# A change to a kernel

A Trainium2 kernel in Tile. Each change is traced through the code before it is run; then its result is given, and at the end why.

## The inputs

From the reference program:

~~~python
kernel_name = 'mk_decoder_preln_d2_seqx_r8_f4d27d'
~~~

The reference program's inputs, by name, type and shape:

~~~text
x: float32 [128, 64, 128]
ctx_1024: float32 [128, 64, 128]
itok_BxS_0_7: int32 [128, 64]
itok_BxS_0_4092: int32 [128, 64]
mask_Bx1xSxS2_ff0: float32 [128, 1, 64, 64]
L0_attn_norm1_w: float32 [128]
L0_attn_W_in: float32 [128, 548]
L0_attn_conv_w: float32 [288, 3]
L0_attn_conv_b: float32 [288]
L0_attn_dt_bias: float32 [4]
L0_attn_A_log: float32 [4]
L0_attn_D: float32 [4]
L0_attn_norm_gate_w: float32 [256]
L0_attn_W_out: float32 [256, 128]
L0_attn_norm2_w: float32 [128]
L0_attn_mlp_w1: float32 [128, 512]
L0_attn_mlp_b1: float32 [512]
L0_attn_mlp_w2: float32 [512, 128]
L0_attn_mlp_b2: float32 [128]
L0_xattn_Wqj: float32 [128, 128]
L0_xattn_Wkj: float32 [128, 128]
L0_xattn_Wvj: float32 [128, 128]
L0_xattn_Wqi: float32 [128, 128]
L0_xattn_Wki: float32 [128, 128]
L0_xattn_Wvi: float32 [128, 128]
L0_xattn_Wout: float32 [128, 128]
L0_xattn_gain: float32 []
L0_xattn_council_weights: float32 [2]
L0_ffn_W1: float32 [512, 128]
L0_ffn_b1: float32 [512]
L0_ffn_W2: float32 [128, 512]
L0_ffn_b2: float32 [128]
L1_attn_Wqkv_w: float32 [384, 128]
L1_attn_Wqkv_b: float32 [384]
L1_attn_conv_w: float32 [128, 128, 3]
L1_attn_conv_b: float32 [128]
L1_attn_out_w: float32 [128, 128]
L1_attn_out_b: float32 [128]
L1_xattn_wq: float32 [128, 16, 8]
L1_xattn_wk: float32 [128, 16, 8]
L1_xattn_wv: float32 [128, 16, 8]
L1_xattn_wo: float32 [16, 8, 128]
L1_ffn_gate_W: float32 [128, 8]
L1_ffn_W1: float32 [8, 128, 256]
L1_ffn_b1: float32 [8, 256]
L1_ffn_W2: float32 [8, 256, 128]
L1_ffn_b2: float32 [8, 128]
~~~

## The kernel

This version passes the check below. Parts that the changes do not touch are left out, as marked.

~~~python
import math
from contextlib import ExitStack, contextmanager
import numpy as np
import concourse.bass as bass
import concourse.tile as tile
from concourse import mybir
from concourse._compat import with_exitstack
F32 = mybir.dt.float32
BF16 = mybir.dt.bfloat16
I32 = mybir.dt.int32
AF = mybir.ActivationFunctionType
ALU = mybir.AluOpType
AX = mybir.AxisListType
PSUM = bass.MemoryType.PSUM
P = 128
S = 64
C = 4
B = 8
GT = C * P
NEG = -1.0e30
MAGIC = 12582912.0
E = 8
_CONST = {}
def _constants():
    p = np.arange(P)
    parts = []
    def put(name, a):
        a = np.asarray(a, np.float32)
        at = sum(x.shape[1] for x in parts)
        _CONST[name] = slice(at, at + a.shape[1])
        parts.append(a)
    put("ident", np.eye(P))
    put("causal", np.where(np.arange(S)[None, :] <= (p % S)[:, None], 0.0, NEG))
    head = p // 8
    qgroup = (head >> 3) * 2 + ((head >> 1) & 1)
    kgroup = ((head >> 2) & 1) * 2 + (head & 1)
    put("mq", (qgroup[:, None] == np.arange(4)[None, :]) / math.sqrt(8.0))
    put("mk", kgroup[:, None] == np.arange(4)[None, :])
    put("parity", (p // S)[:, None] == (np.arange(16) & 1)[None, :])
    put("iota", np.broadcast_to(np.arange(S), (P, S)))
    put("rel", np.broadcast_to(np.arange(5), (P, 5)))
    put("rank", np.broadcast_to(E - np.arange(E), (P, E)))
    put("nhalf", np.full((P, C), -0.5))
    put("ones", np.ones((P, P)))
    return np.concatenate(parts, axis=1).astype(np.float32)
_CONSTANTS = _constants()
@with_exitstack
def tile_decoder(ctx: ExitStack, tc: tile.TileContext, w: dict, const: bass.AP, out: bass.AP, layers: int = 3):
    nc = tc.nc
    V, A, G, T = nc.vector, nc.scalar, nc.gpsimd, nc.tensor
    n_seq = w["x"].shape[0]
    NG = n_seq // B
    NC = NG * C
    assert n_seq % B == 0 and NC <= P
    cpool = ctx.enter_context(tc.tile_pool(name="cpool", bufs=1))
    small = ctx.enter_context(tc.tile_pool(name="small", bufs=3))
    psum = ctx.enter_context(tc.tile_pool(name="psum", bufs=1, space=PSUM))
    dram = ctx.enter_context(tc.tile_pool(name="dram", bufs=1, space=bass.MemoryType.DRAM))
    BANKS = {"a": 3, "b": 3, "c": 2}
    PIPELINE = {"u": 2, "fT": 6, "qm": 3, "km": 2, "sco": 5, "pT": 2, "o": 2, "sel": 2, "r2": 2, "r2T": 2, "ctxT": 5}
    BUFS = {}
    counter = [0]
    pools = {}
    @contextmanager
    def layer_pools(name, side, bufs=2):
        with ExitStack() as scope:
            mp = scope.enter_context(tc.tile_pool(name=f"{name}_w", bufs=1, side=side))
            pools["work"] = scope.enter_context(tc.tile_pool(name=f"{name}_t", bufs=bufs, side=side))
            yield mp
    def bank(tag, dtype=F32):
        counter[0] += 1
        return psum.tile([P, 512], dtype, tag=tag, bufs=BANKS[tag], name=f"ps{tag}{counter[0]}")
    def mm(o, lhsT, rhs, start=True, stop=True):
        T.matmul(o, lhsT=lhsT, rhs=rhs, start=start, stop=stop)
    def evac(i, o, src):
        if i % 2:
            A.copy(o, src)
        else:
            V.tensor_copy(o, src)
    def sm(shape, name, bufs=None):
        counter[0] += 1
        return small.tile(shape, F32, tag=name, name=f"{name}_{counter[0]}", bufs=bufs)
    def wk(shape, name, dtype=F32, bufs=None):
        counter[0] += 1
        return pools["work"].tile(shape, dtype, tag=name, name=f"{name}_{counter[0]}", bufs=bufs)
    xf = w["x"].rearrange("b s d -> (b s) d")
    of = out.rearrange("b s d -> (b s) d")
    cf = w["ctx_1024"].rearrange("b s d -> (b s) d")
    def tokens(ap, g):
        return ap[g * GT : (g + 1) * GT, :].rearrange("(c p) d -> p c d", p=P)
    cst = cpool.tile([P, const.shape[1]], F32, tag="cst", name="cst")
    nc.sync.dma_start(cst, const)
    k = {name: cst[:, at] for name, at in _CONST.items()}
    ident = k["ident"]
    identb = cpool.tile([P, P], BF16, tag="identb", name="identb")
    V.tensor_copy(identb, ident)
    xs = []
    for g in range(NG):
        xg = cpool.tile([P, C, P], F32, tag=f"x{g}", name=f"x{g}")
        nc.sync.dma_start(xg, tokens(xf, g))
        xs.append(xg)
    ctxT = [None] * NG
    rows = [
        ("norm1_w", w["L0_attn_norm1_w"]),
        ("norm2_w", w["L0_attn_norm2_w"]),
        ("gate_w", w["L0_attn_norm_gate_w"]),
        ("conv_b", w["L0_attn_conv_b"][0:256]),
        ("mlp_b1", w["L0_attn_mlp_b1"]),
        ("qkv_b", w["L1_attn_Wqkv_b"]),
        ("conv1_b", w["L1_attn_conv_b"]),
        ("moe_b1", w["L1_ffn_b1"].rearrange("e h -> (e h)")),
    ]
    n_rows = sum(v.shape[0] // P for _, v in rows)
    vrow = cpool.tile([n_rows, P], F32, tag="vrow", name="vrow")
    vec = {}
    at = 0
    vcol = cpool.tile([P, n_rows], F32, tag="vcol", name="vcol")
    for name, v in rows:
        r = v.shape[0] // P
        nc.sync.dma_start(vrow[at : at + r, :], v.rearrange("(r p) -> r p", p=P))
        vec[name] = vcol[:, at : at + r]
        at += r
    pv = bank("a")
    T.transpose(pv[:, :n_rows], vrow, ident[:n_rows, :n_rows])
    V.tensor_copy(vcol, pv[:, :n_rows])
    def broadcast(pool, name, ap, n):
        t = pool.tile([P, n], F32, tag=f"bc_{name}", name=f"bc_{name}")
        nc.sync.dma_start(t, ap.partition_broadcast(P))
        return t
    def load(name, shape, ap, pool):
        t = pool.tile(shape, F32, tag=name, name=name)
        nc.sync.dma_start(t, ap)
        return t
    def in_turns(stages):
        running = [[start, i, 0, 0, None] for i, (_, _, start, _, _) in enumerate(stages)]
        while running:
            r = min(running)
            _, i, n, j, unit = r
            function, units, start, distance, pieces = stages[i]
            unit = function(n) if unit is None else unit
            if next(unit, running) is running:
                n, j, unit = n + 1, -1, None
            if n == units:
                running.remove(r)
            else:
                j += 1
                r[:] = start + distance * (n + j / pieces), i, n, j, unit
    def rsqrt(o, src, mul, eps):
        t = sm([P, C], "rsq")
        G.tensor_scalar(t, src, mul, eps, ALU.mult, ALU.add)
        G.tensor_tensor(o, t, k["nhalf"], ALU.pow)
    def moments(X):
        mv = sm([P, C, 2], "mv")
        st = sm([P, C, 6], "st")
        for c in range(C):
            V.bn_stats(st[:, c, :], X[:, c, :])
            V.bn_aggr(mv[:, c, :], st[:, c, :])
        return mv
    def layernorm(X):
        mv = moments(X)
        rstd = sm([P, C], "rstd")
        rsqrt(rstd, mv[:, :, 1], 1.0, 1e-5)
        u = wk([P, C, P], "u", bufs=BUFS.get("u"))
        for c in range(C):
            V.tensor_scalar(u[:, c, :], X[:, c, :], mv[:, c, 0:1], rstd[:, c : c + 1], ALU.subtract, ALU.mult)
        return u
    def transposed(X, name, i=0, tag="a"):
        pt = bank(tag)
        for c in range(C):
            T.transpose(pt[:, c * P : (c + 1) * P], X[:, c, :], ident)
        o = wk([P, GT], name, bufs=BUFS.get(name))
        evac(i, o, pt)
        return o
    def weight_T(o, src, n, i=0):
        pt = bank("a")
        for r in range(n):
            T.transpose(pt[:, r * P : (r + 1) * P], src[:, r, :], ident)
        evac(i, o, pt[:, : n * P].rearrange("p (r d) -> p r d", d=P))
    def mamba():
        with layer_pools("mamba", "left") as mp:
            def mt(shape, name):
                return mp.tile(shape, F32, tag=name, name=name)
# ... lines 183 to 191 left out
            for i in range(2):
                rows, of = slice(32 * i, 32 * i + 16), slice(256 + 16 * i, 272 + 16 * i)
                V.tensor_copy(wbc[:, rows], win[:, 512 + 16 * i : 528 + 16 * i])
                nc.sync.dma_start(tbc[rows, :], w["L0_attn_conv_w"][of, :])
                nc.sync.dma_start(bcb[rows, :], w["L0_attn_conv_b"][of].unsqueeze(1))
            wout = load("wout", [P, 2, P], w["L0_attn_W_out"].rearrange("(b p) d -> p b d", p=P), mp)
            for b in range(2):
# ... lines 199 to 212 left out
            steps = dram.tile([NC * 4, P], F32, tag="steps", name="steps")
            nega = mt([P, 4], "nega")
            A.activation(nega, alog, AF.Exp)
            V.tensor_scalar(nega, nega, -1.0, None, ALU.mult)
            V.tensor_copy(eye4, ident.unsqueeze(1).to_broadcast([P, 4, P]))
            NB = 4 if NG % 4 == 0 else 1
            hT, mvs, r1s, dts = {}, {}, {}, {}
            def prepare(n):
                M = NB * C
                dt = wk([P, M, 4], "dt", bufs=3)
                for i in range(NB):
                    g = n * NB + i
                    X = xs[g]
# ... lines 226 to 239 left out
                    for c in range(C):
                        V.tensor_scalar(
                            h[:, c, :], X[:, c, :], mv[:, c, 0:1], rs[:, c : c + 1], ALU.subtract, ALU.mult
                        )
                    yield
                    pt = bank("a")
                    for c in range(C):
                        T.transpose(pt[:, c * P : (c + 1) * P], h[:, c, :], ident)
                    ht = wk([P, GT], "hT", bufs=2 * NB + 1)
                    A.copy(ht, pt)
# ... lines 250 to 252 left out
                    V.tensor_tensor(
                        dt[:, i * C : (i + 1) * C, :],
                        pd[:, : C * 4].rearrange("p (c h) -> p c h", h=4),
                        dtb.unsqueeze(1).to_broadcast([P, C, 4]),
                        ALU.add,
                    )
# ... lines 259 to 261 left out
                A.activation(e1, dt, AF.Abs)
                A.activation(e1, e1, AF.Exp, scale=-1.0)
                wp = wk([P, M, 4], "wp")
                V.tensor_scalar(wp, e1, 1.0, None, ALU.add)
# ... lines 266 to 268 left out
                V.tensor_scalar(fix, wp, -1.0, None, ALU.add)
                V.tensor_tensor(fix, e1, fix, ALU.subtract)
                V.reciprocal(wp, wp)
                V.tensor_tensor(fix, fix, wp, ALU.mult)
                V.tensor_tensor(lw, lw, fix, ALU.add)
                V.tensor_scalar(dt, dt, 0.0, None, ALU.max)
                V.tensor_tensor(dt, dt, lw, ALU.add)
                a = wk([P, M, 4], "a")
                V.tensor_tensor(a, dt, nega.unsqueeze(1).to_broadcast([P, M, 4]), ALU.mult)
                A.activation(a, a, AF.Exp)
                pt = bank("a")
                T.transpose(pt[: M * 4, 0:P], a.rearrange("p n h -> p (n h)"), ident)
                rows = wk([P, P], "arows")
                V.tensor_copy(rows[: M * 4], pt[: M * 4, 0:P])
                V.memset(rows[: M * 4].rearrange("p (b s) -> p b s", s=S)[:, :, 0:1], 0.0)
                nc.sync.dma_start(steps[n * M * 4 : (n + 1) * M * 4, :], rows[: M * 4])
            def conv(o, y, raw, n, tap, bias):
                r3 = raw.rearrange("p (b s) -> p b s", s=S)
                y3 = y.rearrange("p (b s) -> p b s", s=S)
                A.activation(y[:n], raw[:n], AF.Identity, scale=tap[:, 2:3], bias=bias)
                for t, d in ((1, 1), (0, 2)):
                    V.scalar_tensor_tensor(
                        y3[:n, :, d:S], r3[:n, :, 0 : S - d], tap[:, t : t + 1], y3[:n, :, d:S], ALU.mult, ALU.add
                    )
                for p0, p1, at in o:
                    A.activation(at, y[p0:p1], AF.Silu)
            parts, rows_of = {}, {}
            def scan(da, c):
                V.tensor_tensor_scan(
                    da[:, c, :], da[:, c, :], eye4.rearrange("p h t -> p (h t)"), 0.0, ALU.mult, ALU.add
                )
# ... lines 300 to 329 left out
            def recur(g):
# ... lines 331 to 378 left out
                X = xs[g]
# ... lines 380 to 421 left out
    def pointers(mp):
        def nat(key):
            t = wk([P, P], "natw", bufs=2)
            nc.sync.dma_start(t, w[f"L0_xattn_{key}"])
            return t
# ... lines 427 to 436 left out
        woT = mp.tile([P, 1, P], F32, tag="woT", name="woT")
        weight_T(woT, nat("Wout").unsqueeze(1), 1)
        wqk = mp.tile([P, 2, P], F32, tag="wqk", name="wqk")
        wvo = mp.tile([P, 2, P], F32, tag="wvo", name="wvo")
# ... lines 441 to 446 left out
        pi = mp.tile([NC, P], I32, tag="pi", name="pi")
        nc.sync.dma_start(pi, w["itok_BxS_0_4092"].rearrange("(c b) s -> c (b s)", b=2))
        pf = mp.tile([NC, P], F32, tag="pf", name="pf")
# ... lines 450 to 452 left out
        idx = mp.tile([P, 3, NC], F32, tag="idx", name="idx")
# ... lines 454 to 457 left out
        def group(g):
# ... lines 459 to 477 left out
            for half in range(2):
                pvo = bank("b")
                for j in range(4):
                    b = half * 4 + j
                    for i in range(2):
                        mm(
                            pvo[i * S : (i + 1) * S, j * P : (j + 1) * P],
                            ctxT[g][:, b * S : (b + 1) * S],
                            wvo[:, i, :],
                        )
# ... lines 488 to 490 left out
            for n in range(3):
                V.tensor_tensor(
                    hot[:, n],
                    k["iota"].unsqueeze(1).to_broadcast([P, C, S]),
                    idx[:, n, g * C : (g + 1) * C].unsqueeze(2).to_broadcast([P, C, S]),
                    ALU.is_equal,
                )
            rid = sm([P, C], "rid")
            pick = wk([P, C, S], "pick")
            V.tensor_tensor(pick, idg, hot[:, 0], ALU.mult)
            V.tensor_reduce(rid, pick, AX.X, ALU.add)
            yield
            uT = transposed(layernorm(xs[g]), "fT", 1)
            yield
            psc = bank("c")
            for b in range(B):
                mm(
                    psc[(b % 2) * S : (b % 2) * S + S, (b // 2) * P : (b // 2) * P + P],
                    uT[:, b * S : (b + 1) * S],
                    kT[:, b].rearrange("p i s -> p (i s)"),
                )
            s3 = sm([P, 3, 2, C], "s3")
            sc4 = psc.rearrange("p (c i s) -> p c i s", c=C, i=2)
            for n in range(3):
                sel = wk([P, 2, C, S], "sel", bufs=BUFS["sel"])
                V.tensor_tensor(
                    sel,
                    sc4.rearrange("p c i s -> p i c s"),
                    hot[:, n].unsqueeze(1).to_broadcast([P, 2, C, S]),
                    ALU.mult,
                )
                V.tensor_reduce(s3[:, n], sel, AX.X, ALU.add)
            yield
            rel, v1, v2 = (s3[:, n, 0, :] for n in range(3))
            cand = sm([P, 6, C], "cand")
            msk = sm([P, 6, C], "msk")
            dif = sm([P, C], "dif")
            V.tensor_tensor(cand[:, 0], v1, v2, ALU.add)
            V.tensor_tensor(cand[:, 1], v1, v2, ALU.max)
            V.tensor_scalar(cand[:, 2], v1, -1.0, None, ALU.mult)
            V.tensor_tensor(cand[:, 3], cand[:, 2], v2, ALU.max)
            V.tensor_tensor(dif, v1, v2, ALU.subtract)
            V.scalar_tensor_tensor(cand[:, 4], dif, -1.0, dif, ALU.mult, ALU.max)
            V.tensor_copy(cand[:, 5], rel)
            V.tensor_tensor(
                msk[:, 0:5],
                rid.unsqueeze(1).to_broadcast([P, 5, C]),
                k["rel"].unsqueeze(2).to_broadcast([P, 5, C]),
                ALU.is_equal,
            )
            V.tensor_reduce(msk[:, 5], msk[:, 0:5].rearrange("p r c -> p c r"), AX.X, ALU.add)
            V.tensor_scalar(msk[:, 5], msk[:, 5], -1.0, 1.0, ALU.mult, ALU.add)
            V.tensor_tensor(cand, cand, msk, ALU.mult)
            V.tensor_reduce(s3[:, 0, 0, :], cand.rearrange("p r c -> p c r"), AX.X, ALU.add)
            yield
            by = s3.rearrange("p n i c -> p (i c) n")
            m3 = sm([P, 2 * C], "m3")
            V.tensor_reduce(m3, by, AX.X, ALU.max)
            s3f = s3.rearrange("p n i c -> p n (i c)")
            V.tensor_tensor(s3f, s3f, m3.unsqueeze(1).to_broadcast([P, 3, 2 * C]), ALU.subtract)
            A.activation(s3f, s3f, AF.Exp)
            V.tensor_reduce(m3, by, AX.X, ALU.add)
            V.reciprocal(m3, m3)
            V.tensor_tensor(s3f, s3f, m3.unsqueeze(1).to_broadcast([P, 3, 2 * C]), ALU.mult)
            yield
            att = wk([P, C, 2, S], "att")
            tmp = [att, wk([P, C, 2, S], "att1"), wk([P, C, 2, S], "att2")]
            for i in range(2):
                for n in range(3):
                    (G if n == 1 else V).tensor_tensor(
                        tmp[n][:, :, i, :],
                        hot[:, n],
                        s3[:, n, i, :].unsqueeze(2).to_broadcast([P, C, S]),
                        ALU.mult,
                    )
            G.tensor_tensor(att, att, tmp[1], ALU.add)
            G.tensor_tensor(att, att, tmp[2], ALU.add)
            yield
            aT = transposed(att.rearrange("p c i s -> p c (i s)"), "fT", 1, "b")
            po = bank("c")
            for b in range(B):
# ... lines 572 to 576 left out
            V.tensor_tensor(xs[g], xs[g], po.rearrange("p (c d) -> p c d", c=C), ALU.add)
        return group
    def ternary(mp):
        b1 = broadcast(mp, "ffn_b1", w["L0_ffn_b1"], 512)
        b2 = broadcast(mp, "ffn_b2", w["L0_ffn_b2"], P)
        def ternary_weight(name, nat):
            tot = sm([P, 1], "wtot")
            V.tensor_reduce(tot, nat, AX.XY, ALU.add, apply_absolute_value=True)
            pw = bank("a")
            mm(pw[:, 0:1], k["ones"], tot)
            ws = mp.tile([P, 1], F32, tag=f"ws{name}", name=f"ws{name}")
            V.tensor_scalar(ws, pw[:, 0:1], 1.0 / 65536.0, 1e-5, ALU.mult, ALU.max)
            rw = sm([P, 1], "rw")
            V.reciprocal(rw, ws)
            V.tensor_scalar(nat, nat, rw, MAGIC, ALU.mult, ALU.add)
            V.tensor_scalar(nat, nat, -MAGIC, 1.0, ALU.add, ALU.min)
            q = wk([P, 4, P], "r", BF16)
            V.tensor_scalar(q, nat, -1.0, None, ALU.max)
            pt = bank("b", BF16)
            for r in range(4):
                T.transpose(pt[:, r * P : (r + 1) * P], q[:, r, :], identb)
            qT = mp.tile([P, 4, P], BF16, tag=f"qT{name}", name=f"qT{name}")
            V.tensor_copy(qT, pt.rearrange("p (r d) -> p r d", d=P))
            V.tensor_scalar(ws, ws, 1.0 / 127.0, None, ALU.mult)
            return qT, ws
        def natural(ap):
            t = wk([P, 4, P], "sco", bufs=BUFS["sco"])
            nc.sync.dma_start(t, ap)
            return t
        q1, ws1 = ternary_weight("1", natural(w["L0_ffn_W1"].rearrange("(b p) d -> p b d", p=P)))
        q2, ws2 = ternary_weight("2", natural(w["L0_ffn_W2"].rearrange("d (b h) -> d b h", b=4)))
        def scales(mx, ws):
            V.tensor_scalar(mx, mx, 1e-5, None, ALU.max)
            inv = sm([P, C], "inv")
            V.reciprocal(inv, mx)
            V.tensor_scalar(inv, inv, 127.0, None, ALU.mult)
            back = sm([P, C], "back")
            V.tensor_scalar(back, mx, ws, None, ALU.mult)
            return inv, back
        def group(g):
            u = layernorm(xs[g])
            yield
            mx = sm([P, C], "mx")
            V.tensor_reduce(mx, u, AX.X, ALU.max, apply_absolute_value=True)
            inv, back = scales(mx, ws1)
            for c in range(C):
                V.tensor_scalar(u[:, c, :], u[:, c, :], inv[:, c : c + 1], MAGIC, ALU.mult, ALU.add)
# ... lines 624 to 639 left out
            yield
            mx2 = sm([P, C], "mx")
            V.tensor_reduce(mx2, h, AX.X, ALU.max, apply_absolute_value=True)
            inv2, back2 = scales(mx2, ws2)
            G.tensor_tensor(xs[g], xs[g], b2.unsqueeze(1).to_broadcast([P, C, P]), ALU.add)
            po = bank("c")
            for c in range(C):
                V.tensor_scalar(h[:, c, :], h[:, c, :], inv2[:, c : c + 1], MAGIC, ALU.mult, ALU.add)
                r2 = wk([P, 512], "r2", BF16, bufs=BUFS["r2"])
                V.tensor_scalar(r2, h[:, c, :], -MAGIC, None, ALU.add)
                pt = bank("b", BF16)
                for b in range(4):
                    T.transpose(pt[:, b * P : (b + 1) * P], r2[:, b * P : (b + 1) * P], identb)
                r2T = wk([P, 512], "r2T", BF16, bufs=BUFS["r2T"])
                A.copy(r2T, pt)
                for b in range(4):
                    mm(po[:, c * P : (c + 1) * P], r2T[:, b * P : (b + 1) * P], q2[:, b, :], b == 0, b == 3)
                yield
            for c in range(C):
                V.scalar_tensor_tensor(
                    xs[g][:, c, :],
                    po[:, c * P : (c + 1) * P],
                    back2[:, c : c + 1],
                    xs[g][:, c, :],
                    ALU.mult,
                    ALU.add,
                )
        return group
    def spread(o, src, scale, bias, engines):
        s3 = src.rearrange("p (b s) -> p b s", s=S)
        for i in range(4):
            if engines[i] == "a":
                A.activation(
                    o[:, :, i, :],
                    s3,
                    AF.Identity,
                    scale=scale[:, i : i + 1],
                    bias=0.0 if bias is None else bias[:, i : i + 1],
                )
            elif bias is None:
                V.tensor_scalar(o[:, :, i, :], s3, scale[:, i : i + 1], None, ALU.mult)
            else:
                V.tensor_scalar(o[:, :, i, :], s3, scale[:, i : i + 1], bias[:, i : i + 1], ALU.mult, ALU.add)
    def values(v9, srcT, wv):
        for half in range(2):
            pvv = bank("a")
            for j in range(4):
                b = half * 4 + j
                for i in range(2):
                    mm(pvv[i * S : (i + 1) * S, j * P : (j + 1) * P], srcT[:, b * S : (b + 1) * S], wv)
            V.tensor_tensor(
                v9[:, half * 4 : half * 4 + 4, :, 0:8],
                pvv.rearrange("p (b h d) -> p b h d", b=4, h=16),
                k["parity"].unsqueeze(1).unsqueeze(3).to_broadcast([P, 4, 16, 8]),
                ALU.mult,
            )
    def attend(qm, km, v9, mask):
        o = wk([P, C, 16, 8], "o", bufs=BUFS["o"])
        def weights(b):
            psc = bank("b")
            for gg in range(2):
                mm(
                    psc[:, gg * 256 : (gg + 1) * 256],
                    qm[:, b, 2 * gg : 2 * gg + 2, :].rearrange("p g q -> p (g q)"),
                    km[:, b].rearrange("p j s -> p (j s)"),
                )
            sco = wk([P, 8, S], "sco", bufs=BUFS["sco"])
            V.tensor_tensor(
                sco,
                psc.rearrange("p (h s) -> p h s", s=S),
                mask(b).unsqueeze(1).to_broadcast([P, 8, S]),
                ALU.add,
            )
            mx = sm([P, 8], "amx", bufs=6)
            V.tensor_reduce(mx, sco, AX.X, ALU.max)
            G.tensor_tensor(sco, sco, mx.unsqueeze(2).to_broadcast([P, 8, S]), ALU.subtract)
            A.activation(sco, sco, AF.Exp)
            return sco
        def means(b, sco, pav):
            ppt = bank("a")
            for i in range(4):
                T.transpose(
                    ppt[:, i * P : (i + 1) * P],
                    sco[:, 2 * i : 2 * i + 2, :].rearrange("p j s -> p (j s)"),
                    ident,
                )
            pT = wk([P, 512], "pT", bufs=BUFS["pT"])
            A.copy(pT, ppt)
            half = b % 2
            for i in range(4):
                for g2 in range(2):
                    n = i * 2 + g2
                    mm(
                        pav[half * S : (half + 1) * S, n * 18 : (n + 1) * 18],
                        pT[:, i * P + g2 * S : i * P + (g2 + 1) * S],
                        v9[:, b, 2 * n : 2 * n + 2, :].rearrange("p h d -> p (h d)"),
                    )
        ahead = 2
        ready = [weights(b) for b in range(ahead)]
        yield
        for b in range(B):
            if b + ahead < B:
                ready.append(weights(b + ahead))
            if b % 2 == 0:
                pav = bank("c")
            means(b, ready[b], pav)
            if b % 2:
                av = pav[:, 0:144].rearrange("p (h d) -> p h d", d=9)
                rs = sm([P, 16], "ars")
                V.reciprocal(rs, av[:, :, 8])
                V.tensor_tensor(
                    o[:, b // 2], av[:, :, 0:8], rs.unsqueeze(2).to_broadcast([P, 16, 8]), ALU.mult
                )
            yield
        return o.rearrange("p c h d -> p c (h d)")
    def value_tiles(mp, name, n):
        tiles = []
        for i in range(n):
            v9 = mp.tile([P, B, 16, 9], F32, tag=f"v9_{name}{i}", name=f"v9_{name}{i}")
            V.tensor_copy(v9[:, :, :, 8], k["parity"].unsqueeze(1).to_broadcast([P, B, 16]))
            tiles.append(v9)
        return tiles
    def causal(mp):
        def natural(shape, ap):
            t = wk(shape, "sco", bufs=BUFS["sco"])
            nc.sync.dma_start(t, ap)
            return t
        nat = natural([P, 3, P], w["L1_attn_Wqkv_w"].rearrange("(r p) d -> p r d", p=P))
        wqkv = mp.tile([P, 3, P], F32, tag="wqkv", name="wqkv")
        weight_T(wqkv, nat, 3)
        nat = natural([P, P, 3], w["L1_attn_conv_w"])
        wconv = mp.tile([P, 3, P], F32, tag="wconv", name="wconv")
        natk = wk([P, 3, P], "sco", bufs=BUFS["sco"])
        V.tensor_copy(natk, nat.rearrange("p i t -> p t i"))
        weight_T(wconv, natk, 3, 1)
        nat = natural([P, P], w["L1_attn_out_w"])
        wo = mp.tile([P, 1, P], F32, tag="wo", name="wo")
        weight_T(wo, nat.unsqueeze(1), 1)
        ob = broadcast(mp, "out_b", w["L1_attn_out_b"], P)
        bias = mp.tile([P, 3, 4], F32, tag="bias", name="bias")
        V.tensor_scalar(bias[:, 0], k["mq"], vec["qkv_b"][:, 0:1], None, ALU.mult)
        V.tensor_scalar(bias[:, 1], k["mk"], vec["qkv_b"][:, 1:2], None, ALU.mult)
        V.tensor_scalar(bias[:, 2], k["mq"], vec["conv1_b"][:, 0:1], None, ALU.mult)
        v9s = value_tiles(mp, "a", 2)
        def group(g):
            uT = transposed(layernorm(xs[g]), "fT", 1)
            yield
            G.tensor_tensor(xs[g], xs[g], ob.unsqueeze(1).to_broadcast([P, C, P]), ALU.add)
            qm = wk([P, B, 4, S], "qm", bufs=BUFS["qm"])
            pq = bank("a")
            mm(pq, wqkv[:, 0, :], uT)
            spread(qm, pq, k["mq"], bias[:, 0], "aavv")
            yield
            km = wk([P, B, 4, S], "km", bufs=BUFS["km"])
            pk = bank("a")
            mm(pk, wqkv[:, 1, :], uT)
            spread(km, pk, k["mk"], bias[:, 1], "aavv")
            yield
            v9 = v9s[g % 2]
            values(v9, uT, wqkv[:, 2, :])
            yield
            def context(q):
                o = yield from attend(q, km, v9, lambda b: k["causal"])
                pt = bank("a")
                for c in range(C):
                    T.transpose(pt[:, c * P : (c + 1) * P], o[:, c, :], ident)
                oT = wk([P, GT], "fT", bufs=BUFS["fT"])
                V.tensor_scalar(oT, pt, vec["qkv_b"][:, 2:3], None, ALU.add)
                return oT
            oT = yield from context(qm)
            pq2 = bank("a")
            i3 = oT.rearrange("p (b s) -> p b s", s=S)
            o3 = pq2.rearrange("p (b s) -> p b s", s=S)
            mm(pq2, wconv[:, 1, :], oT, True, False)
            mm(o3[:, :, 1:S], wconv[:, 0, :], i3[:, :, 0 : S - 1], False, False)
            mm(o3[:, :, 0 : S - 1], wconv[:, 2, :], i3[:, :, 1:S], False, True)
            qm2 = wk([P, B, 4, S], "qm", bufs=BUFS["qm"])
            spread(qm2, pq2, k["mq"], bias[:, 2], "aavv")
            yield
            oT2 = yield from context(qm2)
            po = bank("a")
            for c in range(C):
                mm(po[:, c * P : (c + 1) * P], oT2[:, c * P : (c + 1) * P], wo[:, 0, :])
            V.tensor_tensor(xs[g], xs[g], po.rearrange("p (c d) -> p c d", c=C), ALU.add)
        return group
    def cross(mp):
        wq = load("x_wq", [P, P], w["L1_xattn_wq"].rearrange("h n d -> h (n d)"), mp)
        wkk = load("x_wk", [P, P], w["L1_xattn_wk"].rearrange("h n d -> h (n d)"), mp)
        wv = load("x_wv", [P, P], w["L1_xattn_wv"].rearrange("h n d -> h (n d)"), mp)
        wo = load("x_wo", [P, P], w["L1_xattn_wo"].rearrange("n d h -> (n d) h"), mp)
        v9s = value_tiles(mp, "x", 1)
        def group(g):
            mask = wk([P, B, S], "mask")
            for i in range(2):
                nc.sync.dma_start(
                    mask[i * S : (i + 1) * S],
                    w["mask_Bx1xSxS2_ff0"][g * B : (g + 1) * B].rearrange("b o q s -> q (b o) s"),
                )
            uT = transposed(layernorm(xs[g]), "fT", 1)
            yield
            qm = wk([P, B, 4, S], "qm", bufs=BUFS["qm"])
            pq = bank("a")
            mm(pq, wq, uT)
            spread(qm, pq, k["mq"], None, "aavv")
            yield
            km = wk([P, B, 4, S], "km", bufs=BUFS["km"])
            pk = bank("a")
            mm(pk, wkk, ctxT[g])
            spread(km, pk, k["mk"], None, "aavv")
            yield
            v9 = v9s[0]
            values(v9, ctxT[g], wv)
            yield
            o = yield from attend(qm, km, v9, lambda b: mask[:, b, :])
            oT = transposed(o, "fT")
            po = bank("a")
            for c in range(C):
                mm(po[:, c * P : (c + 1) * P], oT[:, c * P : (c + 1) * P], wo)
            V.tensor_tensor(xs[g], xs[g], po.rearrange("p (c d) -> p c d", c=C), ALU.add)
        return group
    def pipeline():
        BUFS.update(PIPELINE)
        with layer_pools("mid", "left", 1) as mp:
            stages = [stage(mp) for stage in (pointers, ternary, causal, cross)]
            pieces = (8, 9, 24, 13)
            in_turns([(stage, NG, i, 1, pieces[i]) for i, stage in enumerate(stages)])
        BUFS.clear()
    def experts():
        with layer_pools("moe", "right") as mp:
            gw = load("gate_W", [P, E], w["L1_ffn_gate_W"], mp)
            w1 = load("moe_w1", [P, E, 256], w["L1_ffn_W1"].rearrange("e d h -> d e h"), mp)
            w2 = load("moe_w2", [P, E, 2, P], w["L1_ffn_W2"].rearrange("e (b p) d -> p e b d", p=P), mp)
            b2 = load("moe_b2", [E, P], w["L1_ffn_b2"], mp)
            def over(ap):
                return ap.unsqueeze(2).to_broadcast([P, C, E])
            for g in range(NG):
                X = xs[g]
                u = layernorm(X)
                uT = transposed(u, "uT", 1)
                pl = bank("b")
# ... lines 880 to 883 left out
                m = sm([P, 3, C], "gm")
                V.tensor_reduce(m[:, 0], lg, AX.X, ALU.max)
                V.tensor_tensor(gates, lg, over(m[:, 0]), ALU.subtract)
                A.activation(gates, gates, AF.Exp)
                V.tensor_reduce(m[:, 0], gates, AX.X, ALU.add)
                V.reciprocal(m[:, 0], m[:, 0])
                V.tensor_tensor(gates, gates, over(m[:, 0]), ALU.mult)
                one = sm([P, 2, C, E], "one")
                top = sm([P, C], "top")
                for n in range(2):
                    V.tensor_reduce(m[:, n], gates, AX.X, ALU.max)
                    V.tensor_tensor(one[:, n], gates, over(m[:, n]), ALU.is_equal)
                    V.tensor_tensor(one[:, n], one[:, n], k["rank"].unsqueeze(1).to_broadcast([P, C, E]), ALU.mult)
                    V.tensor_reduce(top, one[:, n], AX.X, ALU.max)
                    V.tensor_tensor(one[:, n], one[:, n], over(top), ALU.is_equal)
                    if n == 0:
# ... lines 900 to 916 left out
                for c in range(C):
                    T.transpose(pt[:E, c * P : (c + 1) * P], cw[:, c, :], ident)
                cT = wk([E, GT], "cwT")
                V.tensor_copy(cT, pt[:E, :])
# ... lines 921 to 924 left out
                for e in range(E):
                    hid = wk([P, 2, GT], "ehid", bufs=3)
                    for b in range(2):
                        ph = bank("a")
                        mm(ph, w1[:, e, b * P : (b + 1) * P], uT)
                        A.activation(hid[:, b, :], ph, AF.Relu, bias=vec["moe_b1"][:, 2 * e + b : 2 * e + b + 1])
                    po = bank("c")
                    for c in range(C):
# ... lines 933 to 953 left out
def kernel(**inputs):
    import concourse.bacc as bacc
    from concourse.bass_utils import run_bass_kernel_spmd
    nc = bacc.Bacc("TRN2", target_bir_lowering=False, num_devices=1)
    arrays, w = {}, {}
    for name, a in inputs.items():
        a = np.ascontiguousarray(a)
        a = a.reshape(1) if a.ndim == 0 else a
        arrays[f"in_{name}"] = a
        w[name] = nc.dram_tensor(f"in_{name}", a.shape, mybir.dt.from_np(a.dtype), kind="ExternalInput").ap()
    arrays["in_constants"] = _CONSTANTS
    const = nc.dram_tensor("in_constants", _CONSTANTS.shape, F32, kind="ExternalInput").ap()
    out = nc.dram_tensor("out_0", inputs["x"].shape, F32, kind="ExternalOutput").ap()
    with tile.TileContext(nc) as tc:
        tile_decoder(tc, w, const, out)
    r = run_bass_kernel_spmd(nc, [arrays], core_ids=[0])
    return r.results[0]["out_0"]
~~~

## The check

Each version is built for the chip and then run in the instruction-level simulator with its race detector on. The run must end, and the outputs must be finite and agree with the reference within bounds. A version can fail by a data race, a semaphore race, a deadlock, NaN or inf, wrong values, a read of memory that it has not written, or a refusal by the build. The simulator fills memory that was never written with NaN and refuses most reads of bytes that still belong to an earlier tile. Tile gives a tile its slot at its first write; tiles of one tag take their slots in the order in which the code first writes them, while other ready work may be reordered; a deadlock over slots is found when the kernel is built.

## Change 1, to the kernel above

~~~diff
--- before.py
+++ after.py
@@ -32,10 +32,8 @@
     put("ident", np.eye(P))
     put("causal", np.where(np.arange(S)[None, :] <= (p % S)[:, None], 0.0, NEG))
     head = p // 8
-    qgroup = (head >> 3) * 2 + ((head >> 1) & 1)
-    kgroup = ((head >> 2) & 1) * 2 + (head & 1)
-    put("mq", (qgroup[:, None] == np.arange(4)[None, :]) / math.sqrt(8.0))
-    put("mk", kgroup[:, None] == np.arange(4)[None, :])
+    put("mq", (((head >> 1) & 1)[:, None] == np.arange(2)[None, :]) / math.sqrt(8.0))
+    put("mk", (head & 1)[:, None] == np.arange(2)[None, :])
     put("parity", (p // S)[:, None] == (np.arange(16) & 1)[None, :])
     put("iota", np.broadcast_to(np.arange(S), (P, S)))
     put("rel", np.broadcast_to(np.arange(5), (P, 5)))
@@ -54,10 +52,10 @@
     assert n_seq % B == 0 and NC <= P
     cpool = ctx.enter_context(tc.tile_pool(name="cpool", bufs=1))
     small = ctx.enter_context(tc.tile_pool(name="small", bufs=3))
-    psum = ctx.enter_context(tc.tile_pool(name="psum", bufs=1, space=PSUM))
     dram = ctx.enter_context(tc.tile_pool(name="dram", bufs=1, space=bass.MemoryType.DRAM))
     BANKS = {"a": 3, "b": 3, "c": 2}
-    PIPELINE = {"u": 2, "fT": 6, "qm": 3, "km": 2, "sco": 5, "pT": 2, "o": 2, "sel": 2, "r2": 2, "r2T": 2, "ctxT": 5}
+    MIDDLE = {"a": 2, "s": 1, "c": 2}
+    PIPELINE = {"u": 2, "fT": 6, "qm": 3, "km": 2, "sco": 10, "pT": 2, "o": 2, "sel": 2, "r2": 2, "r2T": 2, "ctxT": 5}
     BUFS = {}
     counter = [0]
     pools = {}
@@ -65,11 +63,15 @@
     def layer_pools(name, side, bufs=2):
         with ExitStack() as scope:
             mp = scope.enter_context(tc.tile_pool(name=f"{name}_w", bufs=1, side=side))
+            pools["psum"] = scope.enter_context(tc.tile_pool(name=f"{name}_p", bufs=1, space=PSUM))
             pools["work"] = scope.enter_context(tc.tile_pool(name=f"{name}_t", bufs=bufs, side=side))
             yield mp
     def bank(tag, dtype=F32):
         counter[0] += 1
-        return psum.tile([P, 512], dtype, tag=tag, bufs=BANKS[tag], name=f"ps{tag}{counter[0]}")
+        if BUFS:
+            tag = "a" if tag == "b" else tag
+            return pools["psum"].tile([P, 512], dtype, tag=tag, bufs=MIDDLE[tag], name=f"ps{tag}{counter[0]}")
+        return pools["psum"].tile([P, 512], dtype, tag=tag, bufs=BANKS[tag], name=f"ps{tag}{counter[0]}")
     def mm(o, lhsT, rhs, start=True, stop=True):
         T.matmul(o, lhsT=lhsT, rhs=rhs, start=start, stop=stop)
     def evac(i, o, src):
@@ -120,9 +122,10 @@
         nc.sync.dma_start(vrow[at : at + r, :], v.rearrange("(r p) -> r p", p=P))
         vec[name] = vcol[:, at : at + r]
         at += r
-    pv = bank("a")
-    T.transpose(pv[:, :n_rows], vrow, ident[:n_rows, :n_rows])
-    V.tensor_copy(vcol, pv[:, :n_rows])
+    with tc.tile_pool(name="first_p", bufs=1, space=PSUM) as pools["psum"]:
+        pv = bank("a")
+        T.transpose(pv[:, :n_rows], vrow, ident[:n_rows, :n_rows])
+        V.tensor_copy(vcol, pv[:, :n_rows])
     def broadcast(pool, name, ap, n):
         t = pool.tile([P, n], F32, tag=f"bc_{name}", name=f"bc_{name}")
         nc.sync.dma_start(t, ap.partition_broadcast(P))
@@ -667,7 +670,7 @@
         return group
     def spread(o, src, scale, bias, engines):
         s3 = src.rearrange("p (b s) -> p b s", s=S)
-        for i in range(4):
+        for i in range(len(engines)):
             if engines[i] == "a":
                 A.activation(
                     o[:, :, i, :],
@@ -695,32 +698,42 @@
             )
     def attend(qm, km, v9, mask):
         o = wk([P, C, 16, 8], "o", bufs=BUFS["o"])
-        def weights(b):
-            psc = bank("b")
-            for gg in range(2):
-                mm(
-                    psc[:, gg * 256 : (gg + 1) * 256],
-                    qm[:, b, 2 * gg : 2 * gg + 2, :].rearrange("p g q -> p (g q)"),
-                    km[:, b].rearrange("p j s -> p (j s)"),
-                )
-            sco = wk([P, 8, S], "sco", bufs=BUFS["sco"])
-            V.tensor_tensor(
-                sco,
-                psc.rearrange("p (h s) -> p h s", s=S),
-                mask(b).unsqueeze(1).to_broadcast([P, 8, S]),
-                ALU.add,
-            )
-            mx = sm([P, 8], "amx", bufs=6)
-            V.tensor_reduce(mx, sco, AX.X, ALU.max)
-            G.tensor_tensor(sco, sco, mx.unsqueeze(2).to_broadcast([P, 8, S]), ALU.subtract)
-            A.activation(sco, sco, AF.Exp)
-            return sco
-        def means(b, sco, pav):
+        def weights(quad):
+            counter[0] += 1
+            banks = pools["psum"].tile([P, 4, 512], F32, tag="s", bufs=MIDDLE["s"], name=f"pss{counter[0]}")
+            for j in range(4):
+                b = 4 * quad + j
+                for r in range(4):
+                    rows = slice(r * 32, r * 32 + 32)
+                    mm(
+                        banks[:, r, j * P : (j + 1) * P],
+                        qm[rows, b].rearrange("p g q -> p (g q)"),
+                        km[rows, b].rearrange("p j s -> p (j s)"),
+                    )
+            scos = []
+            for r in range(4):
+                sco = wk([P, 4, 2, S], "sco", bufs=BUFS["sco"])
+                V.tensor_tensor(
+                    sco,
+                    banks[:, r].rearrange("p (b h s) -> p b h s", b=4, s=S),
+                    mask(4 * quad).unsqueeze(2).to_broadcast([P, 4, 2, S]),
+                    ALU.add,
+                )
+                scos.append(sco)
+            for sco in scos:
+                mx = sm([P, 8], "amx", bufs=6)
+                s3 = sco.rearrange("p b h s -> p (b h) s")
+                V.tensor_reduce(mx, s3, AX.X, ALU.max)
+                G.tensor_tensor(s3, s3, mx.unsqueeze(2).to_broadcast([P, 8, S]), ALU.subtract)
+                A.activation(sco, sco, AF.Exp)
+                yield
+            return scos
+        def means(b, scos, pav):
             ppt = bank("a")
-            for i in range(4):
+            for r in range(4):
                 T.transpose(
-                    ppt[:, i * P : (i + 1) * P],
-                    sco[:, 2 * i : 2 * i + 2, :].rearrange("p j s -> p (j s)"),
+                    ppt[:, r * P : (r + 1) * P],
+                    scos[r][:, b % 4].rearrange("p j s -> p (j s)"),
                     ident,
                 )
             pT = wk([P, 512], "pT", bufs=BUFS["pT"])
@@ -734,15 +747,15 @@
                         pT[:, i * P + g2 * S : i * P + (g2 + 1) * S],
                         v9[:, b, 2 * n : 2 * n + 2, :].rearrange("p h d -> p (h d)"),
                     )
-        ahead = 2
-        ready = [weights(b) for b in range(ahead)]
-        yield
+        ready = yield from weights(0)
         for b in range(B):
-            if b + ahead < B:
-                ready.append(weights(b + ahead))
+            if b % 4 == 0:
+                scos = ready
+            if b == 1:
+                ready = yield from weights(1)
             if b % 2 == 0:
                 pav = bank("c")
-            means(b, ready[b], pav)
+            means(b, scos, pav)
             if b % 2:
                 av = pav[:, 0:144].rearrange("p (h d) -> p h d", d=9)
                 rs = sm([P, 16], "ars")
@@ -776,7 +789,7 @@
         wo = mp.tile([P, 1, P], F32, tag="wo", name="wo")
         weight_T(wo, nat.unsqueeze(1), 1)
         ob = broadcast(mp, "out_b", w["L1_attn_out_b"], P)
-        bias = mp.tile([P, 3, 4], F32, tag="bias", name="bias")
+        bias = mp.tile([P, 3, 2], F32, tag="bias", name="bias")
         V.tensor_scalar(bias[:, 0], k["mq"], vec["qkv_b"][:, 0:1], None, ALU.mult)
         V.tensor_scalar(bias[:, 1], k["mk"], vec["qkv_b"][:, 1:2], None, ALU.mult)
         V.tensor_scalar(bias[:, 2], k["mq"], vec["conv1_b"][:, 0:1], None, ALU.mult)
@@ -785,21 +798,21 @@
             uT = transposed(layernorm(xs[g]), "fT", 1)
             yield
             G.tensor_tensor(xs[g], xs[g], ob.unsqueeze(1).to_broadcast([P, C, P]), ALU.add)
-            qm = wk([P, B, 4, S], "qm", bufs=BUFS["qm"])
+            qm = wk([P, B, 2, S], "qm", bufs=BUFS["qm"])
             pq = bank("a")
             mm(pq, wqkv[:, 0, :], uT)
-            spread(qm, pq, k["mq"], bias[:, 0], "aavv")
-            yield
-            km = wk([P, B, 4, S], "km", bufs=BUFS["km"])
+            spread(qm, pq, k["mq"], bias[:, 0], "av")
+            yield
+            km = wk([P, B, 2, S], "km", bufs=BUFS["km"])
             pk = bank("a")
             mm(pk, wqkv[:, 1, :], uT)
-            spread(km, pk, k["mk"], bias[:, 1], "aavv")
+            spread(km, pk, k["mk"], bias[:, 1], "av")
             yield
             v9 = v9s[g % 2]
             values(v9, uT, wqkv[:, 2, :])
             yield
             def context(q):
-                o = yield from attend(q, km, v9, lambda b: k["causal"])
+                o = yield from attend(q, km, v9, lambda b: k["causal"].unsqueeze(1).to_broadcast([P, 4, S]))
                 pt = bank("a")
                 for c in range(C):
                     T.transpose(pt[:, c * P : (c + 1) * P], o[:, c, :], ident)
@@ -813,8 +826,8 @@
             mm(pq2, wconv[:, 1, :], oT, True, False)
             mm(o3[:, :, 1:S], wconv[:, 0, :], i3[:, :, 0 : S - 1], False, False)
             mm(o3[:, :, 0 : S - 1], wconv[:, 2, :], i3[:, :, 1:S], False, True)
-            qm2 = wk([P, B, 4, S], "qm", bufs=BUFS["qm"])
-            spread(qm2, pq2, k["mq"], bias[:, 2], "aavv")
+            qm2 = wk([P, B, 2, S], "qm", bufs=BUFS["qm"])
+            spread(qm2, pq2, k["mq"], bias[:, 2], "av")
             yield
             oT2 = yield from context(qm2)
             po = bank("a")
@@ -837,20 +850,20 @@
                 )
             uT = transposed(layernorm(xs[g]), "fT", 1)
             yield
-            qm = wk([P, B, 4, S], "qm", bufs=BUFS["qm"])
+            qm = wk([P, B, 2, S], "qm", bufs=BUFS["qm"])
             pq = bank("a")
             mm(pq, wq, uT)
-            spread(qm, pq, k["mq"], None, "aavv")
-            yield
-            km = wk([P, B, 4, S], "km", bufs=BUFS["km"])
+            spread(qm, pq, k["mq"], None, "av")
+            yield
+            km = wk([P, B, 2, S], "km", bufs=BUFS["km"])
             pk = bank("a")
             mm(pk, wkk, ctxT[g])
-            spread(km, pk, k["mk"], None, "aavv")
+            spread(km, pk, k["mk"], None, "av")
             yield
             v9 = v9s[0]
             values(v9, ctxT[g], wv)
             yield
-            o = yield from attend(qm, km, v9, lambda b: mask[:, b, :])
+            o = yield from attend(qm, km, v9, lambda b: mask[:, b : b + 4, :])
             oT = transposed(o, "fT")
             po = bank("a")
             for c in range(C):
@@ -861,7 +874,7 @@
         BUFS.update(PIPELINE)
         with layer_pools("mid", "left", 1) as mp:
             stages = [stage(mp) for stage in (pointers, ternary, causal, cross)]
-            pieces = (8, 9, 24, 13)
+            pieces = (8, 9, 38, 20)
             in_turns([(stage, NG, i, 1, pieces[i]) for i, stage in enumerate(stages)])
         BUFS.clear()
     def experts():
~~~

### Trace

1. Hunks in order.
- Constants: `mq` and `mk` shrink from 4 to 2 columns, keyed on bit 1 and bit 0 of `head`.
- The global `psum` pool goes. `MIDDLE = {"a": 2, "s": 1, "c": 2}` is added, and `sco` goes from 5 to 10 slots.
- `layer_pools` opens a PSUM pool per layer. With `BUFS` set, `bank` maps tag "b" to "a" and takes its counts from `MIDDLE`.
- `pv` moves into its own pool `first_p`.
- `spread` loops over `len(engines)`.
- `weights` becomes a generator per quad: a 4-bank tile `banks`, 16 matmuls of K=32, four `sco` tiles.
- `means` transposes `scos[r][:, b % 4]`, and the `attend` loop is restructured.
- `bias`, `qm`, `km` and `qm2` narrow to 2 groups, and the masks become [P, 4, S].
- `pieces` becomes (8, 9, 38, 20).

2. PSUM space. The mid pool holds a: 2 banks, s: 4×512×4 B = 8 KiB = 4 banks, c: 2 banks. The total is 8 banks, 16 KiB, exactly the limit. A BF16 `bank("b", BF16)` is 1 KiB, padded to a bank, and shares the "a" slots. `first_p` closes before the layers open. Mamba and moe keep 3+3+2 = 8, since `BUFS.clear()` follows the mid block. The space fits as long as the layer pools are not open together, as their `with` blocks indicate.

3. SBUF space. Each `sco` slot is 4×2×64×4 = 2048 B, as before, so five more slots add 10 KiB. `qm` and `km` fall from 8 KiB to 4 KiB a slot over 3+2 slots, which frees 20 KiB. The net use is lower.

4. Head arithmetic. Partition p belongs to head p//8, so rows 32r..32r+31 hold heads 4r..4r+3.
- Head 4r+2g+j has bit 1 = g and bit 0 = j.
- `qm[rows, b]` as (g q) keeps the heads with bit 1 = g, and `km[rows, b]` as (j s) keeps those with bit 0 = j.
- The product at partition (g, q), column (j, s), is therefore the score of head 4r+2g+j alone.
- After the transpose, `pT` block r has partitions (j, s) and columns (g, q).
- The mean matmul uses `n = i * 2 + g2` and heads `2n : 2n+2` = 4i+2g2+{0,1}, and `parity` zeroes the head whose low bit differs from the partition half j.
- For r=3, g=1, j=1 this gives head 15, with n=7 covering heads 14 and 15. The mapping matches.

5. Masks and softmax. `banks[:, r]` is viewed as (b=4, h=2, s=64) = 512 columns, all written by j=0..3. The cross mask `mask[:, 4*quad : 4*quad+4, :]` covers b 0–3 and 4–7, and both partition halves are loaded by the DMA. The causal mask uses `p % S`, which is q. `mx` is [P, 8] for (b h). Only VectorE reads `banks`; GpSimd touches `sco` in SBUF alone.

6. Are the row-tiled matmuls legal, and do they collide? Operands start at partitions 0, 32, 64 and 96, the same for `lhsT` and `rhs`, with K=32, M=128, N=128. The Trainium skill, page "TensorE: Matmul & The Clock Gate", gives those four starts as valid row positions. The Trainium skill, page "PSUM — Partial Sum Buffer", warns that different row tiles must not write one bank together. The output `banks[:, r, ...]` ties row tile r to bank r for every j, so no bank sees two row tiles. Each matmul has start and stop set, so clearing the bits loses no partial sum.

7. Does "s" with one slot block? All 16 matmuls and all four adds that read `banks` are traced before the first `yield` in `weights`. The release needs only four free `sco` slots, which steps 9 to 12 count.

8. Tags "a" and "c". In the printed code every "a" or "b" tile is written and read with no `yield` between, so two slots rotate. In `attend`, `pav = bank("c")` is written at even b and held over `weights(1)`'s four yields. In ternary, `po` is held over four yields. Those are two long holders for two slots. The bodies of the pointers and ternary groups are partly left out, so this count cannot be completed.

9. Life of `sco` in one `attend`. Quad 0's tiles are written together and read by `means` up to b=3. Quad 1's tiles are written at `b == 1` and read up to b=7. One `attend` therefore holds 8 tiles from b=1 through b=3, and 4 tiles otherwise. The `ternary` and `causal` set-up uses of the tag end before `in_turns`.

10. Timing in `in_turns`. Piece j of group n runs at time start + n + j/pieces.
- Causal has 4+12+1+12 = 29 yields, not 38. Cross has 4+12 = 16, not 20. The larger `pieces` only compresses the times, because a unit ends on exhaustion.
- Causal, phase j/38: first `attend` has quad 0 at piece 4 (0.105). Pieces 5–7 resume the softmax, piece 8 does b=0, and quad 1 comes at piece 9 (0.237). Piece 13 does b=1, piece 14 b=2, piece 15 b=3 (0.395), and piece 19 b=7.
- This shows 16 yields per `attend` (4+4+8), which corrects the count above: causal has 4+16+1+16 = 37 yields, so 38 pieces, and cross has 4+16 = 20 yields, so pieces 0..20. The constants agree.
- Cross, phase j/20: quad 0 at piece 4 (0.20), quad 1 at piece 9 (0.45), b=3 at piece 15 (0.75), b=7 at piece 19 (0.95).

11. Overlap. Causal group n+1 (start 2) and cross group n (start 3) share the interval 3+n, for any NG ≥ 2. The trace order of `sco` writes is:
- 0.105: causal quad 0, four tiles live.
- 0.20: cross quad 0, eight live.
- 0.237: causal quad 1, which asks for tiles 9 to 12.

Tiles 9 and 10 get slots. Tile 11 finds all 10 slots taken. Causal quad 0 is released only after `means` for b=3 (0.395), and cross quad 0 only at 0.75.

12. Can reordering free a slot? Causal `means` for b=1..3 reads only quad 0, so the data does not depend on quad 1. It does need slots of other tags, first written in code order.
- Between 0.237 and 0.395 come cross's softmax pieces (0.25–0.35), plus pointers and ternary pieces that take "a" tiles. None of those printed reads quad 1's `sco`.
- The tag `amx` ties them. The order is causal quad 1 r=0 (0.237), cross r=1 (0.25), causal r=1 (0.263), causal r=2 (0.289), cross r=2 (0.30), causal r=3 (0.316), cross r=3 (0.35).
- Causal r=2's `mx` reduces tile 11, which has no slot, so cross r=2 and r=3 stall behind it.
- Causal b=1 (0.342), b=2 (0.368) and b=3 (0.395) take `ppt`, `pT`, `ars` and `pav`. Cross's first `means` is piece 8 at 0.40, just after 0.395, so it does not stand ahead of them in those tags.
- Causal b=1..3 can therefore run ahead and free four slots, provided the "c" tile at b=2 is available.

13. The second overlap. Cross quad 1 at 0.45 meets cross quad 0 and causal quad 1: 12 again.
- Causal quad 1 is released at b=7, piece 19 (0.50). Its means b=5..7 (0.447–0.50) precede cross b=1 (piece 13, 0.65), so they run ahead too.
- At 0.553 (piece 21) causal's second quad 0 meets 8 cross tiles. Release needs cross b=3 at 0.75.
- Cross b=1 (0.65) needs cross quad 0 only, but causal's b=0 `means` (piece 25, 0.658) precedes cross b=2 (0.70) in tags "a" and `pT`.
- That `ppt` transposes all four `scos[r]`, two of which have no slot, and its `pT` must be first written before cross's later `pT` tiles.
- At that point causal quad 1 of the first `attend` is already free, so 8 cross tiles plus 2 fill the ten slots. The remaining two wait on cross b=3, whose `pT` waits on causal b=0, which waits on those two tiles. The cycle is closed.

14. Weighing. Space, operands, banks and values check out. The overlaps at 0.237 and 0.45 can be escaped by reordering, but the one at 0.553–0.75 cannot: 12 `sco` tiles are needed against 10 slots, and the release lies behind the `pT` write order. This holds on every schedule once two groups exist. The forecast is a slot deadlock found when the kernel is built.

Verdict before the run: it deadlocks (chance of passing: 6 in 100).

### Result

The version deadlocked.

~~~text
DeadlockException: Deadlock detected!
Tile cg_1636_7223 (needed by I-7224, InstDMACopy from kernel.py::463) is waiting for a slot of tag 'cg' of pool 'mid_t' (bufs=1); all of that tag's slots are held by cg_1403_6143.
Tile mask_1654_7294 (needed by I-7295, InstDMACopy from kernel.py::847) is waiting for a slot of tag 'mask' of pool 'mid_t' (bufs=1); all of that tag's slots are held by mask_1421_6214.
Tile hot_1716_7560 (needed by I-7561, InstTensorTensor from kernel.py::495) is waiting for a slot of tag 'hot' of pool 'mid_t' (bufs=1); all of that tag's slots are held by hot_1483_6480.
Tile idg_1918_8495 (needed by I-8496, InstDMACopy from kernel.py::472) is waiting for a slot of tag 'idg' of pool 'mid_t' (bufs=1); all of that tag's slots are held by idg_1685_7415.
Tile pss1339_5804 (needed by I-5805, InstMatmult from kernel.py::76) is waiting for a slot of tag 's' of pool 'mid_p' (bufs=1); all of that tag's slots are held by pss1310_5672.
Tile sco_1313_5693 (needed by I-5694, InstTensorTensor from kernel.py::716) is waiting for a slot of tag 'sco' of pool 'mid_t' (bufs=10); all of that tag's slots are held by sco_1233_5336, sco_1234_5338, sco_1235_5340, sco_1236_5342, sco_1287_5584, sco_1288_5586, sco_1289_5588, sco_1290_5590, sco_1311_5689, sco_1312_5691.
Tile psa1351_5864 (needed by I-5865, InstMatmult from kernel.py::734) is waiting for a slot of tag 'a' of pool 'mid_p' (bufs=2); all of that tag's slots are held by psa1334_5775, psa1346_5834.
If the tiles on a line above must be live at the same time, raise bufs= for their tag or give some of them another tag.
  line 980, in kernel: with tile.TileContext(nc) as tc:
~~~

## Trying a fix

Step 13: `sco_1313` is the first attention's third tile to find all 10 slots held, cross holding 1233–1236 and 1287–1290; `psa1334` and `psa1346` are stuck behind it. A repair needs 12 `sco` slots, turns that never want 16, and no `pav` held across a yield.

~~~diff
--- before.py
+++ after.py
@@ -56,5 +56,5 @@
     BANKS = {"a": 3, "b": 3, "c": 2}
     MIDDLE = {"a": 2, "s": 1, "c": 2}
-    PIPELINE = {"u": 2, "fT": 6, "qm": 3, "km": 2, "sco": 10, "pT": 2, "o": 2, "sel": 2, "r2": 2, "r2T": 2, "ctxT": 5}
+    PIPELINE = {"u": 2, "fT": 6, "qm": 3, "km": 2, "sco": 12, "pT": 2, "o": 2, "sel": 2, "r2": 2, "r2T": 2, "ctxT": 5}
     BUFS = {}
     counter = [0]
@@ -752,5 +752,5 @@
             if b % 4 == 0:
                 scos = ready
-            if b == 1:
+            if b == 2:
                 ready = yield from weights(1)
             if b % 2 == 0:
@@ -764,5 +764,5 @@
                     o[:, b // 2], av[:, :, 0:8], rs.unsqueeze(2).to_broadcast([P, 16, 8]), ALU.mult
                 )
-            yield
+                yield
         return o.rearrange("p c h d -> p c (h d)")
     def value_tiles(mp, name, n):
@@ -875,5 +875,5 @@
         with layer_pools("mid", "left", 1) as mp:
             stages = [stage(mp) for stage in (pointers, ternary, causal, cross)]
-            pieces = (8, 9, 38, 20)
+            pieces = (8, 9, 30, 19)
             in_turns([(stage, NG, i, 1, pieces[i]) for i, stage in enumerate(stages)])
         BUFS.clear()
~~~

Each attend now has 12 yields. Cross frees quad 0 at 13/19, before causal's last quad at 22/30, so at most 12 `sco` tiles live in code order. Each `pav` starts and ends between yields, so beside ternary's `po` the two "c" slots suffice; otherwise waiting `pT` tiles would likely close a second cycle. The two slots cost 4 KiB of the space that `qm` and `km` freed. The left-out pointers and ternary lines remain the main risk. Chance of passing: 81 in 100.

The patched version passed the check.

The build finds no slot cycle and the values agree; the patched version was not run on a chip. It cures the `sco` cycle. It gives up the four yields at even `b`, and quad 1 starts after b=1. No run tested a hunk alone, so "needs" is unproven for each of the three parts, and so is the second cycle. "First attention" can only mean the causal stage: `sco_1313` is the third tile of quad 0 in causal's second `attend`.

## Why change 1 failed

The code order comes from the check's description, the held slots from the message: here an `sco` slot frees only after its tile's last reader, and tiles of one tag are first written in code order. A set of waits that closes over two tags cannot be opened by reordering.

Before the change `weights(b)` made one tile a block. An `attend` held two across a yield and three within a turn, so two attends needed 2 + 3 = 5 slots in code order, exactly the old `"sco": 5`. After it, cross's eight tiles and two of causal's four fill the ten slots. Causal's `means` for b=0 waits for the other two, and cross's later `pT` tiles, which must be written before cross can free quad 0, stand behind causal's `pT`. The message shows the `sco` wait; the `pT` order is read from the code.

On a chip. The build stops while the instructions are being ordered, so no program exists and nothing reaches a chip.

The trace in hindsight. Steps 9 and 13 decided it, and both hold.

Step 10's first count was false: "4+12+1+12 = 29 yields" and "4+12 = 16". An `attend` of the failing version yields 4+4+8 = 16 times, giving 37 and 20, as the same step then corrected.

Step 8's "two long holders for two slots" undercounts the printed lines: causal and cross can each hold a `pav` beside ternary's `po`, which makes three. The message lists no wait on "c", and the patched version no longer holds `pav` over a yield, so no run settles that count.

The patched version keeps the code of steps 4, 5 and 6, and its build accepts the space of steps 2 and 3 with two more `sco` slots. That settles space, and values for the simulator only.

To carry over. When a change lengthens how long tiles of a tag stay live, or raises how many are made at once, inside stages interleaved by a generator schedule, count the yields, lay the stages on one timeline and compare the peak of live tiles with `bufs`. At each excess, check whether the releasing reader stands behind a blocked tile in another tag's write order.
